# A change to a kernel

A Trainium2 kernel in Tile for eight cores. Each change is traced through the code before it is run; then its result is given, and at the end why.

## The inputs

From the reference program:

~~~python
kernel_name = 'mk_seq_postln_d1_jaxref_r4_790da4'
~~~

The reference program's inputs, by name, type and shape, before any split over the cores:

~~~text
L0_attn_x: bfloat16 [2, 2048, 256]
L0_attn_norm_w: bfloat16 [256]
L0_attn_norm_b: bfloat16 [256]
L0_attn_in_proj_w: bfloat16 [1024, 256]
L0_attn_conv_w: bfloat16 [512, 1, 4]
L0_attn_conv_b: bfloat16 [512]
L0_attn_x_proj_w: bfloat16 [33, 512]
L0_attn_dt_w: bfloat16 [512, 1]
L0_attn_dt_b: bfloat16 [512]
L0_attn_A_log: bfloat16 [512, 16]
L0_attn_D_skip: bfloat16 [512]
L0_attn_out_proj_w: bfloat16 [256, 512]
L0_ffn_router_w: bfloat16 [256, 8]
L0_ffn_router_b: bfloat16 [8]
L0_ffn_w1: bfloat16 [8, 256, 1024]
L0_ffn_b1: bfloat16 [8, 1024]
L0_ffn_w2: bfloat16 [8, 1024, 256]
L0_ffn_b2: bfloat16 [8, 256]
~~~

## The kernel

This version passes the check below.

~~~python
import numpy as np
import ml_dtypes
from concourse import mybir
import concourse.bass as bass
F = mybir.dt.float32
B = mybir.dt.bfloat16
A = mybir.ActivationFunctionType
O = mybir.AluOpType
ALL = [list(range(8))]
NP = 4
T = 128
CAP = 640
NE = 8
def input_shard_spec():
    return {}
def _consts():
    ident = np.eye(128, dtype=np.float32)
    tri = np.triu(np.ones((128, 128), np.float32))
    red = np.zeros((128, 256), np.float32)
    for dd in range(8):
        red[dd * 16:dd * 16 + 16, 120 + dd] = 1
    ones = np.ones((128, 128), np.float32)
    c = np.concatenate([ident, 2 * ident, tri, ones, red], 1)
    return c.astype(ml_dtypes.bfloat16)
def _percore():
    t = np.zeros((8, 128, 160), np.float32)
    for r in range(8):
        t[r, :, 0] = 1.0 if r > 0 else 0.0
        for q in range(r):
            t[r, q, 32:160] = 1.0
    return t.astype(ml_dtypes.bfloat16)
def kernel(tc, ins, outs):
    nc = tc.nc
    v, s, g, pe = nc.vector, nc.scalar, nc.gpsimd, nc.tensor
    I = {k[3:] if k.startswith("L0_") else k: a[tuple(slice(None) for _ in a.shape)] for k, a in ins.items()}
    pid = nc.sync.partition_id()
    cdram = nc.inline_tensor(_consts(), name="ctab")
    pdram = nc.inline_tensor(_percore(), name="ptab")
    from contextlib import ExitStack
    with ExitStack() as st:
        cp = st.enter_context(tc.sbuf_pool(name="const", bufs=1))
        wk = st.enter_context(tc.sbuf_pool(name="work", bufs=2))
        sc = st.enter_context(tc.sbuf_pool(name="scan", bufs=3))
        pc3 = st.enter_context(tc.sbuf_pool(name="piece", bufs=4))
        tp = st.enter_context(tc.sbuf_pool(name="tmp", bufs=1))
        ps_gen = st.enter_context(tc.psum_pool(name="psg", bufs=4))
        ps_y = st.enter_context(tc.psum_pool(name="psy", bufs=1))
        ps_o = st.enter_context(tc.psum_pool(name="pso", bufs=2))
        ps_a = st.enter_context(tc.psum_pool(name="psa", bufs=1))
        with tc.manual_schedule(engines={mybir.EngineType.Activation, mybir.EngineType.DVE, mybir.EngineType.Pool, mybir.EngineType.PE}):
            _body(tc, nc, I, outs, pid, cdram, pdram, cp, wk, sc, pc3, tp, ps_gen, ps_y, ps_o, ps_a)
def _body(tc, nc, I, outs, pid, cdram, pdram, cp, wk, sc, pc3, tp, ps_gen, ps_y, ps_o, ps_a):
    v, s, g, pe = nc.vector, nc.scalar, nc.gpsimd, nc.tensor
    def setE():
        s.preload_act_table_set("natural_log_exp_and_others")
    def setX():
        s.preload_act_table_set("exp_and_others")
    def setG():
        s.preload_act_table_set("gelu_and_others")
    setE()
    xf = I["attn_x"].flatten_outer_dims()
    xv = xf.rearrange("(p r t) d -> p r t d", p=NP, r=8)
    ct = cp.tile([128, 4 * 128 + 256], B, name="ct")
    ident, ident2, tri, ones = (ct[:, k * 128:(k + 1) * 128] for k in range(4))
    red = ct[:, 512:768]
    x_sb = cp.tile([128, NP, 256], B, name="x_sb")
    xh_sb = [cp.tile([6, 256], B, name=f"xh{j}") for j in range(2)]
    vb = cp.tile([128, 16], B, name="vb")
    cw_b = cp.tile([128, 4, 4], B, name="cw_b")
    pad = cp.tile([128, 1024], B, name="pad")
    al_b = cp.tile([128, 4, 2], B, name="al_b")
    pt = cp.tile([128, 160], B, name="pt")
    rw = cp.tile([128, 2, NE], B, name="rw")
    rb = cp.tile([128, NE], B, name="rb")
    b2 = cp.tile([NE, 256], B, name="b2")
    eps = cp.tile([128, 1], F, name="eps")
    one64 = cp.tile([128, 1], F, name="one64")
    mv = cp.tile([128, NP + 2, 2], F, name="mv")
    rs = cp.tile([128, NP + 2], F, name="rs")
    xwT = cp.tile([128, 4, 128], B, name="xwT")
    wi_n = wk.tile([128, 8, 256], B, name="wi_n", tag="oa", bufs=1)
    xw_n = wk.tile([33, 512], B, name="xw_n", tag="k1", bufs=14)
    wo_n = [wk.tile([128, 4, 128], B, name="wo_n", tag="k1", bufs=14) for _ in range(2)]
    w1 = cp.tile([128, NE, 2, 1024], B, name="w1")
    pre_w = cp.tile([128, 4096], B, name="pre_w", tag="w2_3")
    wiT = pre_w[:, :2048].rearrange("p (k c) -> p k c", k=2)
    diag = pre_w[:, 2048:].rearrange("p (a c) -> p a c", a=16)
    w2 = []
    pmask = pt[:, 0:1]
    ltsel = pt[:8, 32:160]
    v.memset(eps[:], 1e-5)
    v.memset(mv[:], 1.0)
    v.memset(one64[:], 0.0)
    v.memset(one64[64:65, :], 1.0)
    v.memset(rb[:], 0.0)
    v.memset(pad[:], 0.0)
    v.memset(xwT[:], 0.0)
    wiv = I["attn_in_proj_w"].rearrange("(a p) d -> p a d", p=128)
    nc.scalar.dma_start(ct[:, :128], cdram[:, :128])
    nc.scalar.dma_start(wi_n[:, :4], wiv[:, :4])
    nc.scalar.dma_start(wi_n[:, 4:], wiv[:, 4:])
    def halo_load(p):
        dst = xh_sb[p // 2][3 * (p % 2):3 * (p % 2) + 3, :]
        if p == 0:
            prev = (pid + 7) % 8
            nc.sync.dma_start(dst, xv[0, bass.ds(prev, 1), 125:128, :].rearrange("o t d -> (o t) d"))
        else:
            nc.sync.dma_start(dst, xf[bass.ds(pid * 128 + (p * 1024 - 3), 3), :])
    nc.sync.dma_start(x_sb[:, 0, :], xv[0, bass.ds(pid, 1), :, :].rearrange("o t d -> t (o d)"))
    halo_load(0)
    halo_load(1)
    nc.sync.dma_start(x_sb[:, 1, :], xv[1, bass.ds(pid, 1), :, :].rearrange("o t d -> t (o d)"))
    nc.sync.dma_start(pt[:], pdram[bass.ds(pid, 1), :, :].rearrange("o p c -> p (o c)"))
    nc.sync.dma_start(x_sb[:, 2:, :], xv[2:, bass.ds(pid, 1), :, :].rearrange("p o t d -> t (p o) d"))
    halo_load(2)
    halo_load(3)
    al = I["attn_A_log"].rearrange("(a s b d) n -> s (d n) a b", a=4, s=8, b=2)
    for b in range(2):
        nc.sync.dma_start(al_b[:, :, b], al[bass.ds(pid, 1), :, :, b].rearrange("o p a -> p (o a)"))
    g.dma_start(vb[:, 0:2], I["attn_norm_w"].rearrange("(k p) -> p k", p=128))
    g.dma_start(vb[:, 2:4], I["attn_norm_b"].rearrange("(k p) -> p k", p=128))
    g.dma_start(cw_b[:], I["attn_conv_w"].rearrange("(a p) o k -> p a (o k)", p=128))
    g.dma_start(xw_n[:], I["attn_x_proj_w"])
    g.dma_start(ct[:, 128:], cdram[:, 128:])
    g.dma_start(pad[0:1, :512], I["attn_dt_w"].rearrange("c o -> o c"))
    g.dma_start(pad[64:65, :512], I["attn_dt_b"].rearrange("(o c) -> o c", o=1))
    g.dma_start(pad[0:1, 512:], I["attn_conv_b"].rearrange("(o c) -> o c", o=1))
    def load_weights(c, eng):
        e, w = 2 * (c % 4), c // 4
        if w == 0:
            eng.dma_start(w1[:, e:e + 2].rearrange("p e k h -> p (e k) h"),
                          I["ffn_w1"][e:e + 2].rearrange("e (k p) h -> p (e k) h", p=128))
        else:
            t = cp.tile([128, 16, 256], B, name=f"w2_{e // 2}")
            w2.append(t)
            eng.dma_start(t[:], I["ffn_w2"][e:e + 2].rearrange("e (q p) d -> p (e q) d", p=128))
    R = {}
    def fold_load(c, eng):
        if c < 2:
            R[2 * c], R[2 * c + 1] = (sc.tile([128, 1024], B, name="da", bufs=8)[:] for _ in range(2))
        else:
            t = wk.tile([128, 2, 1024], B, name="r3", tag="oa", bufs=1)
            R[2 * c], R[2 * c + 1] = t[:, 0, :], t[:, 1, :]
        for e in (2 * c, 2 * c + 1):
            eng.dma_start(R[e], I["ffn_w1"][e, 0:1, :].broadcast_to([128, 1024]))
        load_weights(c, eng)
    def fold(e):
        v.tensor_tensor(w1[:, e], w1[:, e], R.pop(e)[:, None, :].broadcast_to([128, 2, 1024]), O.subtract)
    def fold_bias(c):
        g.dma_start(w1[0:1, 4 * c:4 * c + 4, 0, :], I["ffn_b1"][4 * c:4 * c + 4, :].rearrange("(o e) h -> o e h", o=1))
    def tr_ps(shape):
        return ps_gen.tile(shape, B, name="g")
    def layer_stats(dst, src, P):
        st6 = wk.tile([P, 6], F, name="st6")
        v.bn_stats(st6[:], src)
        v.bn_aggr(dst, st6[:])
    def rstd(c0, c1):
        s.activation(rs[:, c0:c1], mv[:, c0:c1, 1], A.Ln, bias=eps[:])
        s.activation(rs[:, c0:c1], rs[:, c0:c1], A.Exp, scale=-0.5)
    MC = {0: 0, 1: 2, 2: 3, 3: 4}
    HCOL = (1, 5)
    layer_stats(mv[:, 0, :], x_sb[:, 0, :], 128)
    layer_stats(mv[:6, 1, :], xh_sb[0][:], 6)
    rstd(0, 2)
    vf = cp.tile([128, 4], F, name="vf")
    xnh = cp.tile([6, 256], B, name="xnh")
    hT = cp.tile([128, 2, NP * 3], B, name="hT")
    nw, nb = vf[:, 0:2], vf[:, 2:4]
    def halo(j):
        v.tensor_scalar(xnh[:], xh_sb[j][:], mv[:6, HCOL[j], 0:1], rs[:6, HCOL[j]:HCOL[j] + 1], O.subtract, O.mult)
        ph = tr_ps([128, 2, 16])
        for k in range(2):
            pe.transpose(ph[:, k, :6], xnh[:, k * 128:(k + 1) * 128], ident[:6, :6])
        yield
        for k in range(2):
            v.tensor_scalar(hT[:, k, 6 * j:6 * j + 6], ph[:, k, :6], nw[:, k:k + 1], nb[:, k:k + 1], O.mult, O.add)
        v.tensor_tensor(hT[:, :, 6 * j:6 * j + 3], hT[:, :, 6 * j:6 * j + 3], pmask[:, :, None].broadcast_to([128, 2, 3]), O.mult)
        yield
    PIECE = [dict() for _ in range(NP)]
    def preA(p):
        d = PIECE[p]
        xn = wk.tile([128, 256], B, name="xn")
        v.tensor_scalar(xn[:], x_sb[:, p, :], mv[:, MC[p], 0:1], rs[:, MC[p]:MC[p] + 1], O.subtract, O.mult)
        pw = tr_ps([128, 2, 128])
        for k in range(2):
            pe.transpose(pw[:, k, :], xn[:, k * 128:(k + 1) * 128], ident)
        xT = wk.tile([128, 2, 131], B, name="xT")
        for k in range(2):
            s.activation(xT[:, k, 3:131], pw[:, k, :], A.Identity, bias=nb[:, k:k + 1], scale=nw[:, k:k + 1])
        yield
        v.tensor_copy(xT[:, :, 0:3], hT[:, :, 3 * p:3 * p + 3])
        xi = wk.tile([128, 4, 131], B, name="xi")
        for a2 in range(2):
            pi = ps_gen.tile([128, 2, 131], F, name="g")
            for b in range(2):
                a = 2 * a2 + b
                for k in range(2):
                    pe.matmul(pi[:, b], wiT[:, k, a * 128:(a + 1) * 128], xT[:, k], start=(b == 0 and k == 0), stop=(b == 1 and k == 1))
            s.activation(xi[:, 2 * a2:2 * a2 + 2], pi[:], A.Copy)
        yield
        pcv = ps_gen.tile([128, 4, 128], F, name="g")
        for a in range(4):
            for k in range(4):
                pe.matmul(pcv[:, a], diag[:, 4 * a + k, :], xi[:, a, k:k + 128], start=(a == 0 and k == 0), stop=False)
            pe.matmul(pcv[:, a], pad[:, 512 + a * 128:512 + (a + 1) * 128], ones, start=False, stop=a == 3)
        th = wk.tile([128, 4, 128], B, name="th", tag="k1", bufs=14)
        s.activation(th[:], pcv[:], A.Tanh)
        pz = ps_gen.tile([128, 4, 128], F, name="g")
        for a in range(4):
            for k in range(2):
                pe.matmul(pz[:, a], wiT[:, k, 512 + a * 128:512 + (a + 1) * 128], xT[:, k, 3:131], start=(a == 0 and k == 0), stop=(a == 3 and k == 1))
        thz = wk.tile([128, 4, 128], B, name="thz", tag="k1", bufs=14)
        s.activation(thz[:], pz[:], A.Tanh)
        yield
        xc = wk.tile([128, 4, 128], B, name="xc", tag="k1", bufs=14)
        v.scalar_tensor_tensor(xc[:], th[:], 1.0, pcv[:], O.add, O.mult)
        px0 = ps_gen.tile([128, 128], F, name="g")
        for a in range(4):
            pe.matmul(px0[:], xwT[:, a, :], xc[:, a], start=a == 0, stop=a == 3)
        pb = ps_gen.tile([128, 2, 128], F, name="g")
        for w in range(2):
            for a in range(4):
                pe.matmul(pb[:, w], wx[:, a, w, :], xc[:, a], start=(w == 0 and a == 0), stop=(w == 1 and a == 3))
        sz = pc3.tile([128, 4, 128], B, name="sz")
        v.scalar_tensor_tensor(sz[:], thz[:], 1.0, pz[:], O.add, O.mult)
        yield
        xr = wk.tile([128, 128], B, name="xr", bufs=4)
        s.activation(xr[:], px0[:], A.Identity, bias=one64[:])
        bc = wk.tile([128, 2, 128], B, name="bc", bufs=4)
        s.activation(bc[:], pb[:], A.Copy)
        d.update(xc=xc, xr=xr, bc=bc, sz=sz)
        yield
    def preB(p):
        d = PIECE[p]
        xc, xr, bc = d["xc"], d["xr"], d["bc"]
        pv = ps_gen.tile([128, 4, 128], F, name="g")
        for a in range(4):
            pe.matmul(pv[:, a], pad[:, a * 128:(a + 1) * 128], xr[:], start=a == 0, stop=a == 3)
        ex = wk.tile([128, 4, 128], F, name="ex", bufs=2)
        s.activation(ex[:], pv[:], A.Abs)
        s.activation(ex[:], ex[:], A.Exp, scale=-1.0)
        s.activation(ex[:], ex[:], A.Ln, bias=1.0)
        yield
        dl = wk.tile([128, 4, 128], B, name="dl", tag="k1", bufs=14)
        v.scalar_tensor_tensor(dl[:], pv[:], 0.0, ex[:], O.max, O.add)
        dxs = wk.tile([128, 4, 128], B, name="dxs", tag="k1", bufs=14)
        v.tensor_tensor(dxs[:], dl[:], xc[:], O.mult)
        bca = pc3.tile([128, 8, 2, 128], B, name="bca")
        dla = pc3.tile([64, 8, 128], B, name="dla")
        dxa = pc3.tile([64, 8, 128], B, name="dxa")
        with tc.collective(replica_groups=ALL, shared_outs=[bca[:], dla[:], dxa[:]], sems=3) as cc:
            i0 = cc.remote_dma_broadcast_einops(bca[:].rearrange("p r q t -> p r (q t)"), bc[:].rearrange("p q t -> p (q t)"),
                                                remote_sem=cc.sems[0], repeat="R p f -> S p R f")
            pat = dict(rearrange="R (S j) a f -> S (a j) R f", sizes={"S": 8, "j": 16})
            i1 = cc.remote_dma_broadcast_einops(dla[:], dl[:], remote_sem=cc.sems[1], **pat)
            i2 = cc.remote_dma_broadcast_einops(dxa[:], dxs[:], remote_sem=cc.sems[2], **pat)
            cc.wait_inc(cc.sems[0], i0, acquire=[bca[:]])
            cc.wait_inc(cc.sems[1], i1, acquire=[dla[:]])
            cc.wait_inc(cc.sems[2], i2, acquire=[dxa[:]])
        xcD = pc3.tile([128, 4, 128], B, name="xcD")
        v.tensor_tensor(xcD[:], xc[:], vb[:, 4:8, None].broadcast_to([128, 4, 128]), O.mult)
        d.update(bca=bca, dla=dla, dxa=dxa, xcD=xcD)
        yield
    wx = cp.tile([128, 4, 2, 128], B, name="wx")
    An = cp.tile([128, 8], F, name="An")
    woT = cp.tile([128, 4, 256], B, name="woT")
    def prep_in(hh):
        for k in range(2):
            pw = tr_ps([128, 4, 128])
            for a in range(4):
                pe.transpose(pw[:, a, :], wi_n[:, hh * 4 + a, k * 128:(k + 1) * 128], ident)
            if k == 0:
                v.tensor_scalar(wiT[:, k, hh * 512:(hh + 1) * 512], pw[:].rearrange("p a c -> p (a c)"), 1.0 if hh == 0 else 0.5, None, O.mult)
            else:
                s.activation(wiT[:, k, hh * 512:(hh + 1) * 512], pw[:].rearrange("p a c -> p (a c)"), A.Copy, scale=1.0 if hh == 0 else 0.5)
    def prep_x():
        px = tr_ps([128, 4, 64])
        for a in range(4):
            pe.transpose(px[:, a, :33], xw_n[:, a * 128:(a + 1) * 128], ident[:33, :33])
        v.tensor_copy(xwT[:, :, :33], px[:, :, :33])
        for q in range(2):
            for a in range(4):
                g.tensor_copy(wx[:, a, q, :].rearrange("p (d n) -> p d n", d=8),
                              xwT[:, a, None, 1 + 16 * q:17 + 16 * q].broadcast_to([128, 8, 16]))
    def prep_A():
        s.activation(An[:], al_b[:].rearrange("p a b -> p (a b)"), A.Exp)
        v.tensor_scalar(An[:], An[:], -1.0, None, O.mult)
    def prep_out():
        for b in range(2):
            pw = tr_ps([128, 4, 128])
            for a in range(4):
                pe.transpose(pw[:, a, :], wo_n[b][:, a, :], ident)
            s.activation(woT[:, :, b * 128:(b + 1) * 128], pw[:], A.Copy)
    DA, DX, HL = {}, {}, {}
    def decay(t):
        p, i = divmod(t, 8)
        DA[t] = da = sc.tile([128, 1024], B, name="da", bufs=8)
        nc.sync.dma_start(da[:], PIECE[p]["dla"][8 * i:8 * i + 8].rearrange("p r t -> p (r t)")[:, None].broadcast_to([8, 16, 1024]))
        s.activation(da[:], da[:], A.Exp, scale=An[:, i:i + 1])
    def load_dx(t):
        p, i = divmod(t, 8)
        DX[t] = dx = sc.tile([128, 8, 128], B, name="dx", bufs=6)
        nc.sync.dma_start(dx[:].rearrange("p r t -> p (r t)"),
                          PIECE[p]["dxa"][8 * i:8 * i + 8].rearrange("p r t -> p (r t)")[:, None].broadcast_to([8, 16, 1024]))
    def on_pool(t):
        return t in (3, 4, 5, 6) or (t >= 11 and t % 8 not in (0, 3))
    def drive(t):
        p, i = divmod(t, 8)
        eng = g if on_pool(t) else v
        eng.tensor_tensor(DX[t][:], DX[t][:], PIECE[p]["bca"][:, :, 0, :], O.mult)
    def scan(t):
        p, i = divmod(t, 8)
        h_ = sc.tile([128, 1024], B, name="h", bufs=2)
        v.tensor_tensor_scan(h_[:], DA.pop(t)[:], DX.pop(t)[:].rearrange("p r t -> p (r t)"), 0.0 if p % 2 == 0 else HL[t - 8][0][:], O.mult, O.add)
        HL[t] = [None, h_]
    def keep(t):
        p, i = divmod(t, 8)
        if p % 2 == 0:
            HL[t][0] = cp.tile([128, 1], F, name=f"hl{p}_{i}")
            g.tensor_copy(HL[t][0][:], HL[t][1][:, 1023:1024])
    HC = {}
    def weigh(t):
        HC[t] = hc = sc.tile([128, 8, 128], B, name="hc", bufs=3)
        v.tensor_tensor(hc[:], HL[t][1][:].rearrange("p (r t) -> p r t", r=8), PIECE[t // 8]["bca"][:, :, 1, :], O.mult)
    def reduce(t):
        p, i = divmod(t, 8)
        d = PIECE[p]
        if i == 0:
            d["py"] = ps_y.tile([128, 8, 64], F, name="py")
        hc = HC.pop(t)
        for h in range(2):
            pe.matmul(d["py"][:], red[:, 120 - 8 * i - 64 * h:248 - 8 * i - 64 * h], hc[:, :, 64 * h:64 * h + 64], start=(i == 0 and h == 0), stop=(i == 7 and h == 1))
    cnts = []
    def post(p):
        d = PIECE[p]
        ysb = wk.tile([128, 8, 64], B, name="ysb", bufs=1)
        v.tensor_copy(ysb[:], d["py"][:])
        ya = wk.tile([128, 8, 64], B, name="ya", bufs=1)
        with tc.collective(replica_groups=ALL, shared_outs=[ya[:]], sems=1) as cc:
            (r0,) = cc.sems
            inc = cc.remote_dma_broadcast_einops(
                ya[:], ysb[:], remote_sem=r0, rearrange="R (c j) S t -> S (R j) c t", sizes={"j": 16})
            cc.wait_inc(r0, inc, acquire=[ya[:]])
        yield
        gt = wk.tile([128, 4, 128], B, name="gt", bufs=1)
        for h in range(2):
            v.tensor_tensor(gt[:, :, 64 * h:64 * h + 64], ya[:, 4 * h:4 * h + 4, :], d["xcD"][:, :, 64 * h:64 * h + 64], O.add)
        v.tensor_tensor(gt[:], gt[:], d["sz"][:], O.mult)
        pa = ps_gen.tile([128, 256], F, name="g")
        for a in range(4):
            pe.matmul(pa[:], gt[:, a, :], woT[:, a, :], start=a == 0, stop=False)
        pe.matmul(pa[:], ident2, x_sb[:, p, :], start=False, stop=True)
        yield
        mvp = wk.tile([128, 2], F, name="mvp")
        layer_stats(mvp[:], pa[:], 128)
        r1 = wk.tile([128, 1], F, name="r1")
        s.activation(r1[:], mvp[:, 1:2], A.Ln, bias=eps[:])
        s.activation(r1[:], r1[:], A.Exp, scale=-0.5)
        yield
        x1 = wk.tile([128, 256], B, name="x1")
        v.tensor_scalar(x1[:], pa[:], mvp[:, 0:1], r1[:], O.subtract, O.mult)
        pw = tr_ps([128, 2, 128])
        for k in range(2):
            pe.transpose(pw[:, k, :], x1[:, k * 128:(k + 1) * 128], ident)
        yield
        x1T = wk.tile([128, 2, 128], B, name="x1T")
        v.tensor_copy(x1T[:], pw[:])
        pl_ = ps_gen.tile([128, NE], F, name="g")
        for k in range(2):
            pe.matmul(pl_[:], x1T[:, k, :], rw[:, k, :], start=k == 0, stop=False)
        pe.matmul(pl_[:], ones, rb[:], start=False, stop=True)
        d.update(x1=x1, x1T=x1T)
        yield
        lg = wk.tile([128, NE], F, name="lg")
        v.tensor_copy(lg[:], pl_[:])
        v.memset(x1T[0:1, 0, :], 1.0)
        yield
        m8 = wk.tile([128, 8], F, name="m8")
        v.max(m8[:], lg[:])
        yield
        mk = wk.tile([128, NE], B, name="mk")
        v.tensor_scalar(mk[:], lg[:], m8[:, 1:2], None, O.is_ge)
        nm = wk.tile([128, 1], F, name="nm")
        v.tensor_scalar(nm[:], m8[:, 0:1], -1.0, None, O.mult)
        sm = wk.tile([128, 1], F, name="sm")
        ge = wk.tile([128, NE], F, name="ge")
        s.activation(ge[:], lg[:], A.Exp, bias=nm[:], accum_out=sm[:])
        pcn = ps_gen.tile([1, NE], F, name="g")
        pe.matmul(pcn[:], ones[:, 0:1], mk[:], start=True, stop=True)
        yield
        cn = wk.tile([1, NE], B, name="cn")
        v.tensor_copy(cn[:], pcn[:])
        ca = cp.tile([8, NE], B, name=f"ca{p}")
        with tc.collective(replica_groups=ALL, shared_outs=[ca[:]], sems=1) as cc:
            (r0,) = cc.sems
            inc = cc.remote_dma_broadcast_einops(ca[:], cn[:], remote_sem=r0, repeat="R o e -> S (R o) e")
            cc.wait_inc(r0, inc, acquire=[ca[:]])
        cnts.append(ca)
        yield
        rc = wk.tile([128, 1], F, name="rc")
        v.reciprocal(rc[:], sm[:])
        gm = wk.tile([128, NE], F, name="gm")
        v.scalar_tensor_tensor(gm[:], ge[:], rc[:], mk[:], O.mult, O.mult)
        pp = ps_gen.tile([128, NE], F, name="g")
        pe.matmul(pp[:], tri, mk[:], start=True, stop=False)
        pe.matmul(pp[:], ltsel, ca[:], start=False, stop=p == 0)
        for q in range(p):
            pe.matmul(pp[:], ones[:8, :], cnts[q][:], start=False, stop=q == p - 1)
        yield
        w = wk.tile([128, NE], F, name="w")
        v.scalar_tensor_tensor(w[:], pp[:], CAP + 0.5, gm[:], O.is_lt, O.mult)
        wb = wk.tile([128, NE], B, name="wb")
        v.tensor_copy(wb[:], w[:])
        pt_ = ps_gen.tile([NE, 128], F, name="g")
        pe.matmul(pt_[:], wb[:], ident, start=True, stop=True)
        wT = wk.tile([NE, 128], B, name="wT")
        s.activation(wT[:], pt_[:], A.Copy)
        d.update(w=w, wT=wT)
    def L1(p, e):
        d = PIECE[p]
        hl = []
        for h in range(2):
            phh = ps_gen.tile([128, 4, 128], F, name="g")
            for q in range(4):
                for k in range(2):
                    c = (h * 4 + q) * 128
                    pe.matmul(phh[:, q, :], w1[:, e, k, c:c + 128], d["x1T"][:, k, :], start=(q == 0 and k == 0), stop=(q == 3 and k == 1))
            hs = wk.tile([128, 4, 128], B, name="hs", tag="k1", bufs=14)
            s.activation(hs[:], phh[:], A.Gelu)
            hl.append(hs)
        d["hs", e] = hl
    def L2(p, e):
        d = PIECE[p]
        po = ps_o.tile([128, 256], F, name="po")
        hl = d.pop(("hs", e))
        for h in range(2):
            for q in range(4):
                pe.matmul(po[:], hl[h][:, q, :], w2[e // 2][:, (e % 2) * 8 + h * 4 + q, :], start=(h == 0 and q == 0), stop=(h == 1 and q == 3))
        d["po", e] = po
    def acc(p, e):
        d = PIECE[p]
        if e == 0:
            d["acc"] = ps_a.tile([128, 256], F, name="acc")
            pe.matmul(d["acc"][:], ident, d["x1"][:], start=True, stop=False)
        d["yw", e] = yw = wk.tile([128, 256], B, name="yw", bufs=3)
        s.activation(yw[:], d.pop(("po", e))[:], A.Copy, scale=d["w"][:, e:e + 1])
    def add(p, e):
        d = PIECE[p]
        pe.matmul(d["acc"][:], ident, d.pop(("yw", e))[:], start=False, stop=False)
        if e == NE - 1:
            pe.matmul(d["acc"][:], d["wT"][:], b2[:], start=False, stop=True)
    def ln2a(p):
        d = PIECE[p]
        d["mv2"] = mv2 = wk.tile([128, 2], F, name="mv2")
        layer_stats(mv2[:], d["acc"][:], 128)
        d["r2"] = r2 = wk.tile([128, 1], F, name="r2")
        s.activation(r2[:], mv2[:, 1:2], A.Ln, bias=eps[:])
        s.activation(r2[:], r2[:], A.Exp, scale=-0.5)
    def ln2b(p):
        d = PIECE[p]
        d["ot"] = ot = wk.tile([128, 256], B, name="ot")
        v.tensor_scalar(ot[:], d["acc"][:], d["mv2"][:, 0:1], d["r2"][:], O.subtract, O.mult)
    def ship(p):
        oa = wk.tile([128, 8, 256], B, name="oa", bufs=1)
        with tc.collective(replica_groups=ALL, shared_outs=[oa[:]], sems=1) as cc:
            (r0,) = cc.sems
            inc = cc.remote_dma_broadcast_einops(oa[:], PIECE[p]["ot"][:], remote_sem=r0, repeat="R p f -> S p R f")
            cc.wait_inc(r0, inc, acquire=[oa[:]])
        of = outs[0][:, :, :].flatten_outer_dims().rearrange("(p r t) d -> p t r d", p=NP, r=8)
        nc.sync.dma_start(of[p], oa[:])
    for c in range(2):
        fold_load(c, nc.sync)
    v.tensor_copy(vf[:], vb[:, 0:4])
    A0, A1, A2, A3 = (preA(p) for p in range(NP))
    H0, H1 = halo(0), halo(1)
    g.tensor_scalar(cw_b[:], cw_b[:], 0.5, None, O.mult)
    g.tensor_tensor(diag, ident[:, None, :].broadcast_to([128, 16, 128]),
                    cw_b[:].rearrange("p a k -> p (a k)")[:, :, None].broadcast_to([128, 16, 128]), O.mult)
    next(A0)
    next(H0)
    layer_stats(mv[:, 2, :], x_sb[:, 1, :], 128)
    rstd(2, 3)
    prep_in(0)
    v.tensor_scalar(pad[:, 512:], pad[:, 512:], 0.5, None, O.mult)
    next(H0)
    next(A0)
    next(A1)
    prep_in(1)
    prep_x()
    setG()
    next(A1)
    fold(0)
    fold(1)
    next(A0)
    g.dma_start(vb[:, 4:8], I["attn_D_skip"].rearrange("(k p) -> p k", p=128))
    next(A1)
    next(A0)
    next(A0)
    for q in (2, 3):
        layer_stats(mv[:, MC[q], :], x_sb[:, q, :], 128)
    layer_stats(mv[:6, 5, :], xh_sb[1][:], 6)
    setE()
    PB = [preB(p) for p in range(NP)]
    next(PB[0])
    next(A1)
    next(A1)
    fold(2)
    next(PB[0])
    next(PB[1])
    rstd(3, 6)
    prep_A()
    next(PB[1])
    fold(3)
    def late_loads():
        for b in range(2):
            g.dma_start(wo_n[b][:], I["attn_out_proj_w"][b * 128:(b + 1) * 128, :].rearrange("p (a c) -> p a c", a=4))
        g.dma_start(rw[:], I["ffn_router_w"].rearrange("(k p) e -> p k e", p=128))
        g.dma_start(rb[0:1, :], I["ffn_router_b"].rearrange("(o e) -> o e", o=1))
        g.dma_start(b2[:], I["ffn_b2"])
    setX()
    for t in range(3):
        decay(t)
        load_dx(t)
    drive(0)
    sched = {}
    def at(k, fn, *a):
        sched.setdefault(k, []).append((fn, a))
    at(0, late_loads)
    at(0, next, H1)
    at(0, next, A2)
    at(0, decay, 3)
    at(0, load_dx, 3)
    at(0, next, A3)
    at(1, next, H1)
    at(1, next, A2)
    at(1, decay, 4)
    at(1, load_dx, 4)
    at(1, next, A3)
    at(2, next, A2)
    at(2, decay, 5)
    at(2, load_dx, 5)
    at(2, next, A3)
    at(3, decay, 6)
    at(4, next, A2)
    at(4, decay, 7)
    at(4, next, A3)
    at(5, next, A2)
    at(5, next, A3)
    at(5, setE)
    at(6, next, PB[2])
    at(6, next, PB[3])
    at(7, next, PB[2])
    at(8, next, PB[3])
    at(3, fold_load, 2, nc.scalar)
    at(4, fold_bias, 0)
    at(8, fold, 4)
    at(9, fold, 5)
    at(9, fold_load, 3, nc.scalar)
    at(13, fold, 6)
    at(14, fold, 7)
    at(14, fold_bias, 1)
    for j, k in enumerate((12, 18, 22, 26)):
        at(k, load_weights, 4 + j, nc.scalar)
    at(12, prep_out)
    for j in range(4):
        at(9, decay, 8 + j)
        at(15, decay, 12 + j)
    for q in range(NP):
        k0 = 16 * (q + 1)
        P = post(q)
        offs = (0, 3, 4, 5, 6, 7, 7, 7, 8, 12, 13)
        for o in offs:
            at(k0 + o, next, P, None)
    for q in range(NP):
        k0 = 16 * (q + 1)
        if q < 2:
            for j in range(2):
                at(k0 + 6, decay, 8 * (q + 2) + j)
        at(k0 + 7, setG)
        for e in range(8):
            at(k0 + 13 + e, L2, q, e)
            at(k0 + 7 + e, L1, q, e)
            at(k0 + 14 + e, acc, q, e)
            at(k0 + 15 + e, add, q, e)
        at(k0 + 14, setE)
        if q < 2:
            for j, k in zip(range(2, 8), (15, 16, 17, 18, 20, 21)):
                at(k0 + k, decay, 8 * (q + 2) + j)
        at(k0 + 22, ln2a, q)
        at(k0 + 23, ln2b, q)
        at(k0 + (26 if q < 2 else 23), ship, q)
    def run(k):
        for fn, a in sched.pop(k, ()):
            fn(*a)
    for t in range(32):
        scan(t)
        if t > 0:
            keep(t - 1)
        run(2 * t)
        if t % 8 >= 2:
            reduce(t - 2)
        if t % 8 != 0:
            weigh(t - 1)
        if t % 8 == 7:
            weigh(t)
            reduce(t - 1)
            reduce(t)
        if t + 1 < 32 and not on_pool(t + 1):
            drive(t + 1)
        if t + 3 < 32 and on_pool(t + 3):
            drive(t + 3)
        if t + 6 < 32:
            load_dx(t + 6)
        run(2 * t + 1)
    for k in sorted(sched):
        run(k)
~~~

## The check

Each version is built for the chip and then run in the instruction-level simulator with its race detector on. The run must end, and the outputs must be finite and agree with the reference within bounds. A version can fail by a data race, a semaphore race, a deadlock, NaN or inf, wrong values, a read of memory that it has not written, or a refusal by the build. The simulator fills memory that was never written with NaN and refuses most reads of bytes that still belong to an earlier tile. Tile gives a tile its slot at its first write; tiles of one tag take their slots in the order in which the code first writes them, while other ready work may be reordered; a deadlock over slots is found when the kernel is built. The race detector takes semaphore waits and drains, with what follows from them, as order. Queue order serves between TensorE's matmuls and transposes, except in the row-tile case below; on another engine it does not order a compute instruction's write after an earlier compute instruction's read, whatever the distance. It also counts as data races, when nothing orders them, two engines on one PSUM bank and 32-partition quadrant, reads included; two matmuls from different row tiles of one tiling mode into one bank and quadrant; and two Pool instructions in which different Q7 cores both read or both write the same 16 partitions, the cores being counted from each operand's start partition. A wait on an engine's compute instruction covers its earlier compute instructions. Most reads of SBUF or PSUM bytes last written under another tensor's name are refused, padding included.

## Change 1, to the kernel above

~~~diff
--- before.py
+++ after.py
@@ -139,13 +139,13 @@
         if c < 2:
             R[2 * c], R[2 * c + 1] = (sc.tile([128, 1024], B, name="da", bufs=8)[:] for _ in range(2))
         else:
-            t = wk.tile([128, 2, 1024], B, name="r3", tag="oa", bufs=1)
+            t = wk.tile([128, 2, 1024], B, name=f"r{c}", tag="oa" if c == 2 else "r3", bufs=1)
             R[2 * c], R[2 * c + 1] = t[:, 0, :], t[:, 1, :]
         for e in (2 * c, 2 * c + 1):
             eng.dma_start(R[e], I["ffn_w1"][e, 0:1, :].broadcast_to([128, 1024]))
         load_weights(c, eng)
-    def fold(e):
-        v.tensor_tensor(w1[:, e], w1[:, e], R.pop(e)[:, None, :].broadcast_to([128, 2, 1024]), O.subtract)
+    def fold(e, eng=None):
+        (eng or v).tensor_tensor(w1[:, e], w1[:, e], R.pop(e)[:, None, :].broadcast_to([128, 2, 1024]), O.subtract)
     def fold_bias(c):
         g.dma_start(w1[0:1, 4 * c:4 * c + 4, 0, :], I["ffn_b1"][4 * c:4 * c + 4, :].rearrange("(o e) h -> o e h", o=1))
     def tr_ps(shape):
@@ -205,6 +205,7 @@
             pe.matmul(pcv[:, a], pad[:, 512 + a * 128:512 + (a + 1) * 128], ones, start=False, stop=a == 3)
         th = wk.tile([128, 4, 128], B, name="th", tag="k1", bufs=14)
         s.activation(th[:], pcv[:], A.Tanh)
+        yield
         pz = ps_gen.tile([128, 4, 128], F, name="g")
         for a in range(4):
             for k in range(2):
@@ -303,7 +304,7 @@
         nc.sync.dma_start(dx[:].rearrange("p r t -> p (r t)"),
                           PIECE[p]["dxa"][8 * i:8 * i + 8].rearrange("p r t -> p (r t)")[:, None].broadcast_to([8, 16, 1024]))
     def on_pool(t):
-        return t in (3, 4, 5, 6) or (t >= 11 and t % 8 not in (0, 3))
+        return t in (3, 4, 5, 6) or (t >= 11 and t % 8 != 4)
     def drive(t):
         p, i = divmod(t, 8)
         eng = g if on_pool(t) else v
@@ -481,21 +482,23 @@
     layer_stats(mv[:, 2, :], x_sb[:, 1, :], 128)
     rstd(2, 3)
     prep_in(0)
+    setG()
     v.tensor_scalar(pad[:, 512:], pad[:, 512:], 0.5, None, O.mult)
     next(H0)
     next(A0)
     next(A1)
     prep_in(1)
+    next(A0)
+    next(A1)
+    next(A0)
     prep_x()
-    setG()
-    next(A1)
-    fold(0)
-    fold(1)
     next(A0)
     g.dma_start(vb[:, 4:8], I["attn_D_skip"].rearrange("(k p) -> p k", p=128))
     next(A1)
     next(A0)
-    next(A0)
+    next(A1)
+    fold(0)
+    fold(1)
     for q in (2, 3):
         layer_stats(mv[:, MC[q], :], x_sb[:, q, :], 128)
     layer_stats(mv[:6, 5, :], xh_sb[1][:], 6)
@@ -537,8 +540,10 @@
     at(1, load_dx, 4)
     at(1, next, A3)
     at(2, next, A2)
+    at(2, next, A2)
     at(2, decay, 5)
     at(2, load_dx, 5)
+    at(2, next, A3)
     at(2, next, A3)
     at(3, decay, 6)
     at(4, next, A2)
@@ -552,13 +557,11 @@
     at(7, next, PB[2])
     at(8, next, PB[3])
     at(3, fold_load, 2, nc.scalar)
+    at(6, fold_load, 3, nc.scalar)
     at(4, fold_bias, 0)
-    at(8, fold, 4)
-    at(9, fold, 5)
-    at(9, fold_load, 3, nc.scalar)
-    at(13, fold, 6)
-    at(14, fold, 7)
-    at(14, fold_bias, 1)
+    for e in range(4, 8):
+        at(9, fold, e, g)
+    at(12, fold_bias, 1)
     for j, k in enumerate((12, 18, 22, 26)):
         at(k, load_weights, 4 + j, nc.scalar)
     at(12, prep_out)
@@ -568,27 +571,34 @@
     for q in range(NP):
         k0 = 16 * (q + 1)
         P = post(q)
-        offs = (0, 3, 4, 5, 6, 7, 7, 7, 8, 12, 13)
+        offs = (0, 3, 4, 4, 5, 5, 5, 5, 6, 10, 11) if q == 2 else (0, 3, 4, 5, 6, 7, 7, 7, 8, 12, 13)
         for o in offs:
             at(k0 + o, next, P, None)
     for q in range(NP):
-        k0 = 16 * (q + 1)
+        k0 = 16 * (q + 1) - (2 if q == 2 else 0)
         if q < 2:
             for j in range(2):
                 at(k0 + 6, decay, 8 * (q + 2) + j)
+        if q == 1:
+            at(61, setE)
+            at(61, ln2a, 1)
+            at(61, ln2b, 1)
+            at(67, ship, 1)
         at(k0 + 7, setG)
         for e in range(8):
             at(k0 + 13 + e, L2, q, e)
             at(k0 + 7 + e, L1, q, e)
-            at(k0 + 14 + e, acc, q, e)
-            at(k0 + 15 + e, add, q, e)
-        at(k0 + 14, setE)
+            at(k0 + 14 + e + (q == 2), acc, q, e)
+            at(k0 + 15 + e + (q == 2), add, q, e)
+        if q != 2:
+            at(k0 + 14, setE)
         if q < 2:
             for j, k in zip(range(2, 8), (15, 16, 17, 18, 20, 21)):
                 at(k0 + k, decay, 8 * (q + 2) + j)
-        at(k0 + 22, ln2a, q)
-        at(k0 + 23, ln2b, q)
-        at(k0 + (26 if q < 2 else 23), ship, q)
+        if q != 1:
+            at(k0 + 22 + (q == 2), ln2a, q)
+            at(k0 + 23 + (q == 2), ln2b, q)
+            at(k0 + {0: 26, 2: 25, 3: 23}[q], ship, q)
     def run(k):
         for fn, a in sched.pop(k, ()):
             fn(*a)
@@ -607,8 +617,10 @@
             reduce(t)
         if t + 1 < 32 and not on_pool(t + 1):
             drive(t + 1)
-        if t + 3 < 32 and on_pool(t + 3):
-            drive(t + 3)
+        lead = 3 if t < 8 else 4
+        for u in ((11, 12) if t == 8 else (t + lead,)):
+            if u < 32 and on_pool(u):
+                drive(u)
         if t + 6 < 32:
             load_dx(t + 6)
         run(2 * t + 1)
~~~

### Trace

1. Hunks, in order.
- `fold_load`: for c=3 the tile is `r3` under a new tag `r3`; c=2 is named `r2` and stays on tag `oa`.
- `fold` takes an engine.
- `preA` gets a yield between `th` and `pz`, so it has six segments.
- `on_pool` moves t=16, 19, 24 and 27 to Pool, and t=12, 20 and 28 to DVE.
- Setup: `setG`, the A0/A1 order, `prep_x` and folds 0/1 move.
- `sched`: one extra `next` each for A2 and A3 at key 2; `fold_load` 3 at key 6; folds 4..7 at key 9 on Pool; `fold_bias` 1 at key 12.
- Post offsets for q=2; FFN keys for q=2; `ln2a`, `ln2b`, `ship` for q=1.
- Drive lead 4 from t=9 on, and the pair (11, 12) at t=8.

2. Space for tag `r3`: [128, 2, 1024] bf16 adds 4096 bytes. Pool sums per partition, in bytes: const about 79,100 (`w1` 32768, `w2_0..2` 24576, `pre_w` 8192 shared with `w2_3`, the rest small); work about 38,500 before and 42,600 after; scan 38,912; piece 40,960. The total is about 201,600. The Trainium skill's SBUF page gives about 208 KiB usable, 212,992. About 11 KiB is left, more than padding of the small tiles should use. The name `r2` also occurs in `ln2a`, there with its own tag; the fold tile carries the explicit tag `oa`, so slots are not mixed.

3. Tag `oa`, one slot: `wi_n`, then `r2` at key 3, then ship(0) at key 42. `wi_n` is last read by `prep_in(1)` and `r2` by `fold(5)` at key 9. Both precede the next owner.

4. Pool folds. `fold_load(2)` is at key 3 and `fold_load(3)` at key 6; each fills two `R` entries and `w1[:, e:e+2]`. At key 9 `at(9, fold, e, g)` pops R[4..7], all present. Operands are SBUF bf16, with in1 broadcast over a middle dim, which is legal on Pool. Every operand starts at partition 0, so each Q7 core stays on its own 16 partitions. `fold_bias(1)` overwrites row 0 of experts 4..7 at key 12, after the folds in code, and Tile sees the overlap on `w1`. The first `L1` is at key 23. Row 0 is therefore bias, not folded weight.

5. Count of `preA` segments. A0: #1 early, #2 after H0, #3 and #4 around A1#2, `prep_x`, #5, then #6 after A1#3. A1: #1, #2, #3, #4, then the two kept calls after `next(PB[0])` give #5 and #6. A2 and A3: keys 0, 1, 2, 2, 4, 5, which is six each. None raises StopIteration early, and `d.update` happens before its PB step: PB[0] follows A0#6, PB[1] follows A1#6, PB[2] and PB[3] come at key 6.

6. Does moved work read unwritten bytes? A0#4 reads `wiT[:, k, 512+...]`, written by `prep_in(1)` above it. A0#5 reads `xwT` and `wx`, written by `prep_x` just before. A0#3 reads `pad[:, 512:]`, already halved, and `diag`, built before `next(A0)`. A1#2 reads `hT[:, :, 3:6]`, written by H0's second half.

7. PSUM tag `g`, four slots, with `pcv0` now held across other work. Live after A0#3: pcv0. A1#2 adds two `pi`, making 3, and both are freed by Copy. A0#4: pcv0, pz0. `prep_x`: a third, freed by its DVE copy. A0#5: `xc` frees pcv0, then px0 and pb with pz0 make 3. A1#3: px0, pb, pcv1. A0#6 frees two. A1#4: pcv1, pz1. PB[0]: pv0 makes 3. A1#5: `xc` frees pcv1, px0 and pb make 4, then `sz` frees pz1. Four suffice.

8. Would a strict rotation of slots break this? The tiles go pcv0, pi, pi, pz0, `px`; a rotating slot would put `px` on pcv0, whose last reader `xc` sits behind `px`'s copy on DVE, a cycle. Tile, however, takes a slot from a free pool, and the two `pi` slots are free by then. Some doubt remains here, but it is small.

9. Key 2 then holds pcv2, pz2, pcv3, pz3, four tiles. At key 4 `xc` frees pcv2 for px0; `pb` needs pz2's slot, whose reader `sz` is on DVE and depends only on `thz` and `pz`, not on `pb`. No cycle.

10. Tag `k1`, 14 slots: early at most about eight are live. For q=2, L1 runs at keys 53..60 and L2 at 59..66. At key 59 `L2(2,0)` is registered (e=0) before `L1(2,6)` (e=6): 12 live, minus 2, plus 2. q=1's last L2 is at key 52, so the pieces do not overlap.

11. Drives. t=0..7 use u=3..10, giving Pool 3, 4, 5, 6. t=8 tests 11 and 12: 11 goes to Pool, and 12%8=4 is left to DVE at t=11. t=9 gives u=13, and t=27 gives 31. DVE at t+1 covers 1, 2, 7, 8, 9, 10, 12, 20, 28, and 0 is driven before the loop. Each of 0..31 is driven once. `load_dx(13)` comes at t=7, before t=9; `load_dx(31)` at t=25, before t=27. A `dx` slot for u is freed by scan(u-6), which never waits on drive(u). Piece 2's `bca` is set at key 7 and piece 3's at key 8; u=16 is driven at t=12 and u=24 at t=20.

12. post(2), k0=48: steps at 48, 51, 52, 52, 53 four times, 54, 58, 59, eleven in all. `py` is complete after reduce(23) at t=23, and key 48 runs at t=24. At key 53 the post entries are registered first, so `x1T` with its row of ones and the Exp of step 8 come before `setG` and `L1(2,0)`. `decay(31)`, also at 53, is registered under q=1, before that `setG`. `w` is written at 59; `acc(2,0)` runs at 61.

13. The single `acc` bank: add(1,7) is at 54, ln2a(1) and ln2b(1) at 61, and `acc(2,0)` at 61. The q=1 entries are registered first, so both readers precede the new first write. acc(2,7) is at 68, add(2,7) at 69, and ln2a(2) at 46+23=69 is registered after that add; ln2b(2) is at 70 and acc(3,0) at 78.

14. `po`, two slots: L2(2,0) at 59 and L2(2,1) at 60; at 61 `acc(2,0)` is registered at e=0, before `L2(2,2)` at e=2. One slot is free in time. `yw`, with three slots, is read by `add` one key later.

15. Activation tables: Gelu of L1(2,7) is at 60, `setE` at 61 comes before ln2a(1), and post(3)'s Ln is at 68. `setG` follows at 71. The Trainium skill's ScalarE page says a load is normally placed before every activation that needs one, so misplacement would cost time rather than values.

16. Ships: q=0 at 42, q=1 at 67 after ln2b(1) at 61, q=2 at 71 after 70, q=3 at 87 after ln2b(3). `ot` has two slots: ot(2) reuses ot(0)'s, sent long before; ot(3) reuses ot(1)'s. All cores issue the collectives in the same order.

17. No fault has been found. The riskiest access is `px` in `prep_x` while pcv0 is held, closed by the free slots left after the `pi` Copies; next is `acc(2,0)` over acc(1), closed by the registration of `at(61, ln2b, 1)` before the q=2 loop. The forecast is a pass.

Verdict before the run: it passes the check (chance of passing: 86 in 100).

### Result

The version passed the check.

## Why change 1 passed

A near version deadlocked:

~~~text
concourse.bass_interp.DeadlockException: Deadlock detected!
Tile acc_2093 (needed by I-2094, InstMatmult from kernel.py::445) is waiting for a slot of tag 'acc' (without tag= or offset=, a tile's tag is its name) of pool 'psa' (bufs=1); all of that tag's slots are held by acc_1669.
If the tiles on a line above must be live at the same time, raise bufs= for their tag or give some of them another tag.
Core 0, ins I-2098, InstMatmult from kernel.py::439 deadlocked waiting for instruction I-2094, InstMatmult from kernel.py::445 to start in instruction I-2098
[cut]
~~~

From that version to this one:

~~~diff
--- before.py
+++ after.py
@@ -581,7 +581,7 @@
                 at(k0 + 6, decay, 8 * (q + 2) + j)
         if q == 1:
-            at(62, setE)
-            at(62, ln2a, 1)
-            at(62, ln2b, 1)
+            at(61, setE)
+            at(61, ln2a, 1)
+            at(61, ln2b, 1)
             at(67, ship, 1)
         at(k0 + 7, setG)
@@ -589,6 +589,6 @@
             at(k0 + 13 + e, L2, q, e)
             at(k0 + 7 + e, L1, q, e)
-            at(k0 + 14 + e, acc, q, e)
-            at(k0 + 15 + e, add, q, e)
+            at(k0 + 14 + e + (q == 2), acc, q, e)
+            at(k0 + 15 + e + (q == 2), add, q, e)
         if q != 2:
             at(k0 + 14, setE)
@@ -597,6 +597,6 @@
                 at(k0 + k, decay, 8 * (q + 2) + j)
         if q != 1:
-            at(k0 + 22, ln2a, q)
-            at(k0 + 23, ln2b, q)
+            at(k0 + 22 + (q == 2), ln2a, q)
+            at(k0 + 23 + (q == 2), ln2b, q)
             at(k0 + {0: 26, 2: 25, 3: 23}[q], ship, q)
     def run(k):
~~~

The tightest place is PSUM pool `psa`: `ps_a` has `bufs=1`, so `acc` of piece 2 can take its slot only after the last reader of piece 1's `acc`, `ln2b(1)`. The change brings piece 2's FFN forward (`k0` = 46) and moves piece 1's `ln2a` and `ln2b` to key 61.

In the passing version `acc(2,0)` runs at 46+14+0+1 = 61. `at(61, ln2b, 1)` is registered in the q=1 pass of the loop, before q=2's `at(k0 + 14 + e + (q == 2), acc, q, e)`, and `run` keeps that order within a key.

The near version put `acc(2,0)` at 60 and the readers at 62. Its message names the pair of tiles: `acc_2093` waits for the only slot of tag 'acc', held by `acc_1669`. By the code the cycle is this: TensorE stops at `acc(2,0)`'s first matmul, and `L2(2,1)` and `L1(2,7)`, both at key 60 but registered later, stand behind it. `L1(2,7)`'s Gelu at 60 and `acc(2,1)`'s activation at 61 need those results, `ln2a(1)`'s `Ln` at 62 is behind both on ScalarE, and `ln2b(1)`, which would free the slot, needs that `Ln`. Moving the readers alone to 61 would leave `acc(2,0)` at 60 ahead of `L1(2,7)`, and so the same cycle. Moving `acc(2,0)` alone to 61 would leave nothing ahead of the `Ln` at 62 that needs TensorE work behind `acc(2,0)`, so the code shows no cycle there; neither was run. The rule, one slot and first writes in code order, comes from the check's statement of Tile; the message shows the one slot held.

On a chip. No chip run of this version is shown, and a pass in the simulator leaves that open.

The trace in hindsight. The forecast was right. Step 13 decided it: with "both readers precede the new first write" it names the order that the near version lacked. Step 17 ranked `px` above it, but the near run shows the single `acc` slot as the place that breaks.

Step 1 is false by omission: "moves t=16, 19, 24 and 27 to Pool". t=11 moves too, since 11%8 is 3, so five values move; step 11 has it right.

Step 8 left a doubt about slot rotation of tag `g` ("Some doubt remains here"); the pass settles that this order builds and runs. Recounting the segments in step 5, the keys in steps 10 to 16 and the space in step 2 (about 201,600 bytes) gives the same numbers.

To carry over. When one piece's work is brought forward past another's in a hand-written schedule, check each tag with `bufs=1`: it is safe to issue the old tile's last reader before the new tile's first write, including the registration order inside one key; otherwise nothing that reader waits for may stand behind that write.
